# A change to a kernel

A Trainium2 kernel in Tile for eight cores. Each change is traced through the code before it is run; then its result is given, and at the end why.

## The inputs

The reference program's inputs, by name, type and shape, before any split over the cores:

~~~text
x: bfloat16 [8, 256, 64, 64]
L0_conv_w_q: bfloat16 [256, 256]
L0_conv_w_kv: bfloat16 [512, 256]
L0_conv_w_sr: bfloat16 [256, 256, 4, 4]
L0_conv_norm_g: bfloat16 [256]
L0_conv_norm_b: bfloat16 [256]
L0_conv_w_out: bfloat16 [256, 256]
L0_conv_gamma_s: bfloat16 [1]
L1_conv_w_qkv: bfloat16 [768, 256]
L1_conv_w_dw: bfloat16 [768, 1, 5, 5]
L1_conv_w_pw: bfloat16 [96, 8, 8]
L1_conv_w_proj: bfloat16 [256, 512]
L1_conv_bn_gamma: bfloat16 [256]
L1_conv_bn_beta: bfloat16 [256]
L1_conv_bn_mean: bfloat16 [256]
L1_conv_bn_var: bfloat16 [256]
~~~

## The kernel

This version passes the check below.

~~~python
from contextlib import ExitStack
import concourse.bass as bass
from concourse import mybir
BF = mybir.dt.bfloat16
F32 = mybir.dt.float32
A = mybir.AluOpType
AF = mybir.ActivationFunctionType
AX = mybir.AxisListType
N_CORES = 8
HEADS = 8
D = 32
SR_EPS = 1e-6
ATT_EPS = 1e-15
BN_EPS = 1e-6
PADW = 68
def input_shard_spec():
    return {"x": (("core_a", "core_b", "hbm"), None, None, None)}
class Kernel:
    def __init__(self, tc, ins, outs, es):
        self.tc, self.nc, self.ins, self.out, self.es = tc, tc.nc, ins, outs[0], es
        self.const = es.enter_context(tc.sbuf_pool(name="const", bufs=1))
        self.ps = es.enter_context(tc.psum_pool(name="ps", bufs=4))
    def P(self, dt=F32):
        n = 512 if dt == F32 else 1024
        return self.ps.tile([128, 2, n], dt, tag="P", name="P")
    def transpose_weight(self, src, n_ot, n_ct, dst, copy):
        nc = self.nc
        todo = [(ct, ot) for ct in range(n_ct) for ot in range(n_ot)]
        flat = dst.rearrange("p a b -> p (a b)")
        for s in range(0, len(todo), 16):
            part = todo[s : s + 16]
            p = self.P(BF)
            pf = p[:].rearrange("p a b -> p (a b)")
            for n, (ct, ot) in enumerate(part):
                nc.tensor.transpose(
                    pf[:, n * 128 : (n + 1) * 128], src(ot, ct), self.ident[:]
                )
            copy(flat[:, s * 128 : (s + len(part)) * 128], pf[:, : len(part) * 128])
    def build(self):
        tc, nc, ins = self.tc, self.nc, self.ins
        const = self.const
        V, S, G, T = nc.vector, nc.scalar, nc.gpsimd, nc.tensor
        S.preload_act_table_set("natural_log_exp_and_others")
        x = const.tile([128, 2, 4096], BF, name="x")
        xin = ins["x"].rearrange("b (t p) h w -> p t (b h w)", p=128)
        pro_es = ExitStack()
        pro = pro_es.enter_context(tc.sbuf_pool(name="pro", bufs=1))
        wsr_n = pro.tile([128, 2, 4096], BF, name="wsr_n")
        wsr_in = ins["L0_conv_w_sr"].rearrange("(t p) c a b -> p t (c a b)", p=128)
        for t in range(2):
            nc.sync.dma_start(out=wsr_n[:, t], in_=wsr_in[:, t])
            nc.sync.dma_start(out=x[:, t], in_=xin[:, t])
        wq_n = pro.tile([128, 2, 256], BF, name="wq_n")
        nc.scalar.dma_start(out=wq_n[:], in_=ins["L0_conv_w_q"].rearrange("(t p) c -> p t c", p=128))
        wkv_n = pro.tile([128, 4, 256], BF, name="wkv_n")
        nc.scalar.dma_start(out=wkv_n[:], in_=ins["L0_conv_w_kv"].rearrange("(t p) c -> p t c", p=128))
        wo_n = pro.tile([128, 2, 256], BF, name="wo_n")
        nc.scalar.dma_start(out=wo_n[:], in_=ins["L0_conv_w_out"].rearrange("(t p) c -> p t c", p=128))
        wp_n = pro.tile([128, 2, 512], BF, name="wp_n")
        nc.scalar.dma_start(out=wp_n[:], in_=ins["L1_conv_w_proj"].rearrange("(t p) c -> p t c", p=128))
        wz_n = pro.tile([128, 6, 256], BF, name="wz_n")
        dw = pro.tile([128, 6, 25], BF, name="dw")
        pw = pro.tile([128, 6, 8], BF, name="pw")
        wz_in = ins["L1_conv_w_qkv"].rearrange("(u n y d) c -> y u n d c", u=2, n=16, y=3)
        dw_in = ins["L1_conv_w_dw"].rearrange("(u n y d) o a b -> y u n d (o a b)", u=2, n=16, y=3)
        pw_in = ins["L1_conv_w_pw"].rearrange("(u n y) o i -> y u n o i", u=2, n=16)
        for y in range(3):
            for u in range(2):
                t = 2 * y + u
                nc.gpsimd.dma_start(out=wz_n[:, t], in_=wz_in[y, u])
                nc.gpsimd.dma_start(out=dw[:, t], in_=dw_in[y, u])
                nc.gpsimd.dma_start(out=pw[:, t], in_=pw_in[y, u])
        vecs = {}
        small = pro.tile([128, 7, 2], BF, name="small")
        for n, k in enumerate(["L0_conv_norm_g", "L0_conv_norm_b", "L1_conv_bn_gamma", "L1_conv_bn_beta", "L1_conv_bn_mean", "L1_conv_bn_var"]):
            nc.scalar.dma_start(out=small[:, n], in_=ins[k].rearrange("(t p) -> p t", p=128))
        nc.scalar.dma_start(out=small[:, 6, 0:1], in_=ins["L0_conv_gamma_s"].rearrange("(p o) -> p o", o=1).broadcast_to([128, 1]))
        smf = const.tile([128, 7, 2], F32, name="smf")
        V.tensor_copy(smf[:, 0:6], small[:, 0:6])
        V.tensor_copy(smf[:, 6, 0:1], small[:, 6, 0:1])
        ident = const.tile([128, 128], BF, name="ident")
        self.ident = ident
        G.memset(ident[:], 0.0)
        G.affine_select(out=ident[:], in_=ident[:], compare_op=A.not_equal, fill=1.0, base=0, pattern=[[-1, 128]], channel_multiplier=1)
        mask8 = const.tile([128, 16, 8], BF, name="mask8")
        G.memset(mask8[:], 1.0)
        G.affine_select(out=mask8[:], in_=mask8[:], compare_op=A.is_ge, fill=0.0, base=0, pattern=[[-8, 16], [0, 8]], channel_multiplier=1)
        G.affine_select(out=mask8[:], in_=mask8[:], compare_op=A.is_ge, fill=0.0, base=7, pattern=[[8, 16], [0, 8]], channel_multiplier=-1)
        mask8f = mask8[:].rearrange("p a b -> p (a b)")
        ones = const.tile([128, 32], BF, name="ones")
        G.memset(ones[:], 1.0)
        oh = const.tile([128, 2, 128], BF, name="oh")
        G.memset(oh[:], 0.0)
        for a in range(4):
            for g in range(2):
                G.affine_select(out=oh[:, g], in_=oh[:, g], compare_op=A.not_equal, fill=1.0, base=-(32 * a + g), pattern=[[0, 128]], channel_multiplier=1)
        fold = const.tile([128, 4, 32], BF, name="fold")
        G.memset(fold[:], 0.0)
        for a in range(-3, 4):
            G.affine_select(out=fold[:], in_=fold[:], compare_op=A.not_equal, fill=1.0, base=32 * a, pattern=[[-32, 4], [-1, 32]], channel_multiplier=1)
        eps_t = const.tile([128, 2], F32, name="eps_t")
        V.memset(eps_t[:, 0:1], ATT_EPS)
        V.memset(eps_t[:, 1:2], SR_EPS)
        mx = [const.tile([128, 128], BF, name=f"mx{i}") for i in range(2)]
        for m in mx:
            V.memset(m[:], 0.0)
        qp = const.tile([128, 6, PADW, PADW], BF, name="qp")
        for t in range(6):
            G.memset(qp[:, t, 0:2], 0.0)
            G.memset(qp[:, t, 66:68], 0.0)
            G.memset(qp[:, t, 2:66, 0:2], 0.0)
            G.memset(qp[:, t, 2:66, 66:68], 0.0)
        inv = const.tile([128, 2], F32, name="inv")
        bnb = const.tile([128, 2], F32, name="bnb")
        tmp = const.tile([128, 2], F32, name="tmp")
        V.tensor_scalar(tmp[:], smf[:, 5], BN_EPS, None, A.add)
        S.activation(tmp[:], tmp[:], AF.Ln)
        S.activation(tmp[:], tmp[:], AF.Exp, scale=-0.5)
        V.tensor_tensor(inv[:], smf[:, 2], tmp[:], A.mult)
        V.tensor_tensor(bnb[:], smf[:, 4], inv[:], A.mult)
        V.tensor_tensor(bnb[:], smf[:, 3], bnb[:], A.subtract)
        for t in range(2):
            V.tensor_scalar(wp_n[:, t], wp_n[:, t], inv[:, t : t + 1], None, A.mult)
            V.tensor_scalar(wo_n[:, t], wo_n[:, t], smf[:, 6, 0:1], None, A.mult)
        vcopy = lambda o, i: V.tensor_copy(o, i)
        scopy = lambda o, i: S.copy(o, i)
        wsrT = pro.tile([128, 32, 256], BF, name="wsrT")
        wsr_v = wsr_n[:].rearrange("p t (k c s) -> p t k s c", k=2, s=16)
        self.transpose_weight(lambda ot, k: wsr_v[:, ot, k // 16, k % 16], 2, 32, wsrT[:], vcopy)
        wqT = const.tile([128, 2, 256], BF, name="wqT")
        self.transpose_weight(lambda ot, ct: wq_n[:, ot, ct * 128 : (ct + 1) * 128], 2, 2, wqT[:], scopy)
        wkvT = const.tile([128, 2, 512], BF, name="wkvT")
        self.transpose_weight(lambda ot, ct: wkv_n[:, ot, ct * 128 : (ct + 1) * 128], 4, 2, wkvT[:], scopy)
        woT = const.tile([128, 2, 256], BF, name="woT")
        self.transpose_weight(lambda ot, ct: wo_n[:, ot, ct * 128 : (ct + 1) * 128], 2, 2, woT[:], scopy)
        wzT = const.tile([128, 2, 768], BF, name="wzT")
        self.transpose_weight(lambda ot, ct: wz_n[:, ot, ct * 128 : (ct + 1) * 128], 6, 2, wzT[:], scopy)
        wpT = const.tile([128, 4, 256], BF, name="wpT")
        self.transpose_weight(lambda ot, ct: wp_n[:, ot, ct * 128 : (ct + 1) * 128], 2, 4, wpT[:], scopy)
        wc = const.tile([128, 6, 25, 32], BF, name="wc")
        bd = pro.tile([128, 6, 128], BF, name="bd")
        V.tensor_tensor(
            bd[:].rearrange("p t (g i) -> p t g i", i=8),
            pw[:].unsqueeze(2).broadcast_to([128, 6, 16, 8]),
            mask8[:].unsqueeze(1).broadcast_to([128, 6, 16, 8]),
            A.mult,
        )
        pbd = self.P(BF)
        pbf = pbd[:].rearrange("p a b -> p (a b)")
        for t in range(6):
            T.transpose(pbf[:, t * 128 : (t + 1) * 128], bd[:, t], ident[:])
        bt = pro.tile([128, 6, 32], BF, name="bt")
        for i in range(4):
            V.tensor_copy(
                bt[32 * i : 32 * i + 32],
                pbf[32 * i : 32 * i + 32, : 6 * 128].rearrange("p (t k) -> p t k", t=6)[:, :, 32 * i : 32 * i + 32],
            )
        for t in range(6):
            G.tensor_tensor(
                wc[:, t],
                bt[:, t].unsqueeze(1).broadcast_to([128, 25, 32]),
                dw[:, t].unsqueeze(2).broadcast_to([128, 25, 32]),
                A.mult,
            )
        xs = x[:].rearrange("p t (h a w b) -> p t h a w b", h=16, a=4, b=4)
        xrT = pro.tile([128, 2, 256], BF, name="xrT")
        psr = self.P()
        for m in range(2):
            for k in range(32):
                ct, tap = k // 16, k % 16
                T.matmul(
                    psr[:, m, 0:256],
                    lhsT=wsrT[:, k, 128 * m : 128 * m + 128],
                    rhs=xs[:, ct, :, tap // 4, :, tap % 4],
                    start=(k == 0),
                    stop=(k == 31),
                )
        xrb = pro.tile([128, 2, 256], BF, name="xrb")
        S.copy(xrb[:], psr[:, :, 0:256])
        avg = pro.tile([128, 128], BF, name="avg")
        V.memset(avg[:], 1.0 / 256.0)
        pst_ = self.P()
        for m in range(2):
            T.matmul(pst_[:, 0, 0:256], lhsT=avg[:], rhs=xrb[:, m], start=(m == 0), stop=(m == 1))
        mu = pro.tile([128, 256], F32, name="mu")
        S.copy(mu[:], pst_[:, 0, 0:256])
        xc = pro.tile([128, 2, 256], F32, name="xc")
        V.tensor_tensor(xc[:], psr[:, :, 0:256], mu[:].unsqueeze(1).broadcast_to([128, 2, 256]), A.subtract)
        sq = pro.tile([128, 2, 256], BF, name="sq")
        V.tensor_tensor(sq[:], xc[:], xc[:], A.mult)
        for m in range(2):
            T.matmul(pst_[:, 1, 0:256], lhsT=avg[:], rhs=sq[:, m], start=(m == 0), stop=(m == 1))
        rs = pro.tile([128, 256], F32, name="rs")
        S.activation(rs[:], pst_[:, 1, 0:256], AF.Ln, bias=eps_t[:, 1:2])
        S.activation(rs[:], rs[:], AF.Exp, scale=-0.5)
        V.tensor_tensor(xc[:], xc[:], rs[:].unsqueeze(1).broadcast_to([128, 2, 256]), A.mult)
        for m in range(2):
            V.tensor_scalar(xrT[:, m], xc[:, m], smf[:, 0, m : m + 1], smf[:, 1, m : m + 1], A.mult, A.add)
        kT = const.tile([128, 2, 256], BF, name="kT")
        vv = const.tile([128, 2, 256], BF, name="vv")
        pk = self.P()
        for g in range(2):
            for ct in range(2):
                T.matmul(pk[:, g, 0:256], lhsT=wkvT[:, ct, g * 128 : (g + 1) * 128], rhs=xrT[:, ct], start=(ct == 0), stop=(ct == 1))
        V.tensor_scalar(kT[:], pk[:, :, 0:256], D ** -0.5, None, A.mult)
        pv = self.P()
        for jb in range(2):
            for ct in range(2):
                T.matmul(pv[:, jb, 0:256], lhsT=xrT[:, ct, jb * 128 : (jb + 1) * 128], rhs=wkvT[:, ct, 256:512], start=(ct == 0), stop=(ct == 1))
        V.tensor_copy(vv[:], pv[:, :, 0:256])
        pro_es.close()
        att_es = ExitStack()
        att = att_es.enter_context(tc.sbuf_pool(name="att", bufs=2))
        for ib in range(8):
            sl = slice(512 * ib, 512 * ib + 512)
            pq = self.P()
            for g in range(2):
                for ct in range(2):
                    T.matmul(pq[:, g], lhsT=wqT[:, ct, g * 128 : (g + 1) * 128], rhs=x[:, ct, sl], start=(ct == 0), stop=(ct == 1))
            q = att.tile([128, 2, 512], BF, name="q")
            V.tensor_copy(q[:], pq[:])
            pnm = self.P(BF)
            for c in range(4):
                m = mx[c % 2]
                for pr in range(2):
                    pm = self.P()
                    for g in range(2):
                        for a2 in range(2):
                            a = 2 * pr + a2
                            T.matmul(
                                pm[:, a2, 256 * g : 256 * g + 256],
                                lhsT=q[32 * a : 32 * a + 32, g, 128 * c : 128 * c + 128],
                                rhs=kT[32 * a : 32 * a + 32, g],
                                start=True,
                                stop=True,
                            )
                    V.tensor_reduce(
                        m[:].rearrange("p (a r) -> p a r", r=32)[:, 2 * pr : 2 * pr + 2, 0:2],
                        pm[:].rearrange("p a (g j) -> p a g j", g=2),
                        axis=AX.X,
                        op=A.max,
                    )
                T.transpose(pnm[:, 0, 128 * c : 128 * c + 128], m[:], ident[:])
            nm = att.tile([128, 512], BF, name="nm")
            V.tensor_scalar(nm[:], pnm[:, 0, 0:512], -1.0, None, A.mult)
            ao = att.tile([128, 2, 512], BF, name="ao")
            for g in range(2):
                pav = self.P()
                for jb in range(2):
                    for pr in range(2):
                        pst = self.P()
                        for a2 in range(2):
                            a = 2 * pr + a2
                            r = slice(32 * a, 32 * a + 32)
                            T.matmul(pst[:, a2], lhsT=kT[r, g, 128 * jb : 128 * jb + 128], rhs=q[r, g], start=True, stop=False)
                        for a2 in range(2):
                            a = 2 * pr + a2
                            r = slice(32 * a, 32 * a + 32)
                            T.matmul(pst[:, a2], lhsT=oh[r, g], rhs=nm[r], start=False, stop=True)
                        e = att.tile([128, 2, 512], BF, name="e", bufs=4)
                        S.activation(e[:], pst[:], AF.Exp)
                        for a2 in range(2):
                            a = 2 * pr + a2
                            r = slice(32 * a, 32 * a + 32)
                            h = 4 * g + a
                            T.matmul(pav[r, 0], lhsT=vv[:, jb, 32 * h : 32 * h + 32], rhs=e[:, a2], start=(jb == 0), stop=(jb == 1), skip_group_check=True)
                            T.matmul(pav[r, 1], lhsT=ones[:], rhs=e[:, a2], start=(jb == 0), stop=(jb == 1), skip_group_check=True)
                rc = att.tile([128, 512], F32, name="rc")
                S.activation(rc[:], pav[:, 1], AF.Ln)
                S.activation(rc[:], rc[:], AF.Exp, scale=-1.0)
                V.tensor_tensor(ao[:, g], pav[:, 0], rc[:], A.mult)
            po = self.P()
            for m in range(2):
                for g in range(2):
                    T.matmul(po[:, m], lhsT=woT[:, g, m * 128 : (m + 1) * 128], rhs=ao[:, g], start=(g == 0), stop=(g == 1))
            V.tensor_tensor(x[:, :, sl], po[:], x[:, :, sl], A.add)
            for t2 in range(3):
                pz = self.P()
                for t in (2 * t2, 2 * t2 + 1):
                    for ct in range(2):
                        T.matmul(pz[:, t % 2], lhsT=wzT[:, ct, t * 128 : (t + 1) * 128], rhs=x[:, ct, sl], start=(ct == 0), stop=(ct == 1))
                S.copy(
                    qp[:, 2 * t2 : 2 * t2 + 2, 2 + 8 * ib : 10 + 8 * ib, 2:66],
                    pz[:].rearrange("p t (h w) -> p t h w", w=64),
                )
        att_es.close()
        l1 = self.es.enter_context(tc.sbuf_pool(name="l1", bufs=1))
        rot = self.es.enter_context(tc.sbuf_pool(name="rot", bufs=2))
        kvr = l1.tile([128, 2, 132], F32, name="kvr")
        kva = l1.tile([128, 2, 32], F32, name="kva")
        V.memset(kvr[:], 0.0)
        V.memset(kva[:], 0.0)
        rq = l1.tile([128, 2, 4096], BF, name="rq")
        for u in range(2):
            for r in range(4):
                G.tensor_scalar(
                    rq[:, u, 1024 * r : 1024 * r + 1024].rearrange("p (h w) -> p h w", w=64),
                    qp[:, u, 2 + 16 * r : 18 + 16 * r, 2:66], 0.0, None, A.max,
                )
        qf = qp[:].rearrange("p t h w -> p t (h w)")
        for u in range(2):
            for c0 in range(0, 34, 8):
                n = min(8, 34 - c0)
                kvt = rot.tile([128, 2, 1024], BF, name="kvt")
                pt = self.P(BF)
                for y in range(2):
                    for c in range(n):
                        at = 2 * PADW + 128 * (c0 + c)
                        T.transpose(pt[:, y, 128 * c : 128 * c + 128], qf[:, 2 + 2 * y + u, at : at + 128], ident[:])
                V.tensor_scalar(kvt[:, 0, : 128 * n], pt[:, 0, : 128 * n], 0.0, None, A.max)
                V.tensor_copy(kvt[:, 1, : 128 * n], pt[:, 1, : 128 * n])
                pkv = self.P()
                for c in range(n):
                    cs = slice(128 * c, 128 * c + 128)
                    T.matmul(pkv[:, 0, 0:128], lhsT=kvt[:, 1, cs], rhs=kvt[:, 0, cs], start=(c == 0), stop=(c == n - 1))
                    T.matmul(pkv[:, 1, 0:1], lhsT=kvt[:, 0, cs], rhs=ones[:, 0:1], start=(c == 0), stop=(c == n - 1))
                V.tensor_tensor(kvr[:, u, 0:128], pkv[:, 0, 0:128], kvr[:, u, 0:128], A.add)
                V.tensor_tensor(kvr[:, u, 128:129], pkv[:, 1, 0:1], kvr[:, u, 128:129], A.add)
        aq = l1.tile([128, 2, 4, 2, 512], BF, name="aq")
        ksp = l1.tile([128, 2, 4, 2], F32, name="ksp")
        def conv(t, r, sink):
            pcs = [self.P(), self.P()]
            for tap in range(25):
                dy, dx = tap // 5, tap % 5
                for i in range(4):
                    for j in range(4):
                        row = 32 * r + 8 * j + dy
                        T.matmul(
                            pcs[i // 2][32 * j : 32 * j + 32, i % 2],
                            lhsT=wc[32 * i : 32 * i + 32, t, tap],
                            rhs=qp[32 * i : 32 * i + 32, t, row : row + 8, dx : dx + 64],
                            start=(tap == 0),
                            stop=(tap == 24),
                            skip_group_check=True,
                        )
            sink(pcs)
        for u in range(2):
            for r in range(2):
                kt = rot.tile([128, 4, 512], BF, name="kt")
                vt = rot.tile([128, 4, 512], BF, name="vt")
                def ksink(pcs):
                    kc = rot.tile([128, 4, 512], BF, name="kc")
                    for i in range(4):
                        S.activation(kc[:, i], pcs[i // 2][:, i % 2], AF.Relu, accum_out=ksp[:, u, i, r : r + 1])
                    for i in range(4):
                        V.transpose(kt[:, i], kc[:, i])
                def vsink(pcs):
                    vc = rot.tile([128, 4, 512], BF, name="vc")
                    for h in range(2):
                        S.copy(vc[:, 2 * h : 2 * h + 2], pcs[h][:])
                    for i in range(4):
                        V.transpose(vt[:, i], vc[:, i])
                conv(2 + u, r, ksink)
                conv(4 + u, r, vsink)
                pka = self.P()
                for i in range(4):
                    for pb in range(16):
                        T.matmul(
                            pka[32 * i : 32 * i + 32, 0, 0:32],
                            lhsT=vt[:, i, 32 * pb : 32 * pb + 32],
                            rhs=kt[:, i, 32 * pb : 32 * pb + 32],
                            start=(pb == 0),
                            stop=(pb == 15),
                            skip_group_check=True,
                        )
                V.tensor_tensor(kva[:, u], pka[:, 0, 0:32], kva[:, u], A.add)
        for u in range(2):
            for r in range(2):
                def qsink(pcs):
                    for h in range(2):
                        S.activation(aq[:, u, 2 * h : 2 * h + 2, r], pcs[h][:], AF.Relu)
                conv(u, r, qsink)
        kvm = l1.tile([128, 2, 128], BF, name="kvm")
        dnr = l1.tile([128, 2, 128], BF, name="dnr")
        for u in range(2):
            V.tensor_tensor(kvm[:, u], kvr[:, u, 0:128], mask8f, A.mult)
            V.tensor_scalar(dnr[:, u], mask8f, kvr[:, u, 128:129], None, A.mult)
        wmr = l1.tile([128, 2, 256], BF, name="wmr")
        pw_ = self.P()
        for u in range(2):
            T.matmul(pw_[:, u, 0:256], lhsT=kvm[:, u], rhs=wpT[:, u], start=True, stop=True)
        V.tensor_copy(wmr[:], pw_[:, :, 0:256])
        kam = l1.tile([128, 2, 4, 32], BF, name="kam")
        m8 = l1.tile([128, 32], BF, name="m8")
        for i in range(4):
            V.tensor_copy(m8[32 * i : 32 * i + 32], mask8f[32 * i : 32 * i + 32, 32 * i : 32 * i + 32])
        for u in range(2):
            V.tensor_tensor(
                kam[:, u],
                kva[:, u].unsqueeze(1).broadcast_to([128, 4, 32]),
                m8[:].unsqueeze(1).broadcast_to([128, 4, 32]),
                A.mult,
            )
        wma = l1.tile([128, 2, 4, 256], BF, name="wma")
        for i2 in range(2):
            for u in range(2):
                pa = self.P()
                for ii in range(2):
                    i = 2 * i2 + ii
                    r_ = slice(32 * i, 32 * i + 32)
                    T.matmul(pa[:, ii, 0:256], lhsT=kam[r_, u].rearrange("p j d -> p (j d)"), rhs=wpT[r_, 2 + u], start=True, stop=True)
                V.tensor_copy(wma[:, u, 2 * i2 : 2 * i2 + 2], pa[:, :, 0:256])
        ksb = l1.tile([128, 8], F32, name="ksb")
        ksh = l1.tile([128, 8], BF, name="ksh")
        ksl = l1.tile([128, 8], BF, name="ksl")
        V.tensor_tensor(ksb[:], ksp[:].rearrange("p u i r -> p (u i) r")[:, :, 0], ksp[:].rearrange("p u i r -> p (u i) r")[:, :, 1], A.add)
        V.tensor_copy(ksh[:], ksb[:])
        V.tensor_tensor(ksl[:], ksb[:], ksh[:], A.subtract)
        pks = self.P()
        foldf = fold[:].rearrange("p a b -> p (a b)")
        T.matmul(pks[:, 0, 0:8], lhsT=foldf, rhs=ksh[:], start=True, stop=False)
        T.matmul(pks[:, 0, 0:8], lhsT=foldf, rhs=ksl[:], start=False, stop=True)
        ks = l1.tile([128, 8], F32, name="ks")
        V.tensor_copy(ks[:], pks[:, 0, 0:8])
        dna = l1.tile([128, 8, 128], BF, name="dna")
        for b in range(8):
            V.tensor_scalar(dna[:, b], mask8f, ks[:, b : b + 1], None, A.mult)
        ydr = nc.dram_tensor("y_mine", [2, 128, 4096], BF)
        ya = nc.dram_tensor("y_all", [8, 2, 128, 4096], BF)
        aqf = aq[:].rearrange("p u i r n -> p (u i) r n")
        def recip(pd):
            l = rot.tile([128, 2, 512], F32, name="l")
            S.activation(l[:], pd[:], AF.Ln, bias=eps_t[:, 0:1])
            rr = rot.tile([128, 2, 512], BF, name="rr")
            S.activation(rr[:], l[:], AF.Exp, scale=-1.0)
            return rr
        for r in range(2):
            qa = rot.tile([128, 8, 512], BF, name="qa", bufs=1)
            for b2 in range(4):
                pd = self.P()
                for k in range(2):
                    b = 2 * b2 + k
                    T.matmul(pd[:, k], lhsT=dna[:, b], rhs=aqf[:, b, r], start=True, stop=True)
                rr = recip(pd)
                V.tensor_tensor(qa[:, 2 * b2 : 2 * b2 + 2], aqf[:, 2 * b2 : 2 * b2 + 2, r], rr[:], A.mult)
            qr = rot.tile([128, 2, 4, 512], BF, name="qr", bufs=1)
            for u in range(2):
                for j2 in range(2):
                    pd = self.P()
                    for k in range(2):
                        n = 2048 * r + 512 * (2 * j2 + k)
                        T.matmul(pd[:, k], lhsT=dnr[:, u], rhs=rq[:, u, n : n + 512], start=True, stop=True)
                    rr = recip(pd)
                    n = 2048 * r + 1024 * j2
                    V.tensor_tensor(qr[:, u, 2 * j2 : 2 * j2 + 2], rq[:, u, n : n + 1024].rearrange("p (k n) -> p k n", k=2), rr[:], A.mult)
            for m in range(2):
                py = [self.P(), self.P()]
                ms = slice(128 * m, 128 * m + 128)
                for u in range(2):
                    for j in range(4):
                        T.matmul(py[j // 2][:, j % 2], lhsT=wmr[:, u, ms], rhs=qr[:, u, j], start=(u == 0), stop=False)
                for b in range(8):
                    for j in range(4):
                        js = slice(32 * j, 32 * j + 32)
                        T.matmul(py[j // 2][:, j % 2], lhsT=wma[js, b // 4, b % 4, ms], rhs=qa[js, b], start=False, stop=(b == 7))
                for h in range(2):
                    n = 2048 * r + 1024 * h
                    y = rot.tile([128, 1024], BF, name="y")
                    V.scalar_tensor_tensor(y[:], py[h][:].rearrange("p a b -> p (a b)"), bnb[:, m : m + 1], x[:, m, n : n + 1024], A.add, A.add)
                    nc.sync.dma_start(out=ydr[m, :, n : n + 1024], in_=y[:])
        with tc.collective(replica_groups=[list(range(8))], shared_outs=[ya[:]], sems=1) as cc:
            (recv,) = cc.sems
            inc = cc.remote_dma_broadcast_einops(ya[:].rearrange("r m p n -> (r m p) n"), ydr[:].rearrange("m p n -> (m p) n"), remote_sem=recv, repeat="R a n -> S (R a) n")
            cc.wait_inc(recv, inc, acquire=[ya[:]])
        nc.sync.dma_start(out=self.out.rearrange("b c h w -> b (c h w)").rearrange("b (z k) -> (b z) k", z=16), in_=ya[:].rearrange("r m p n -> r (m p n)").rearrange("b (z k) -> (b z) k", z=16))
def kernel(tc, ins, outs):
    with ExitStack() as es:
        Kernel(tc, ins, outs, es).build()
~~~

## The check

Each version is built for the chip and then run in the instruction-level simulator with its race detector on. The run must end, and the outputs must be finite and agree with the reference within bounds. A version can fail by a data race, a semaphore race, a deadlock, NaN or inf, wrong values, a read of memory that it has not written, or a refusal by the build. The simulator fills memory that was never written with NaN and refuses most reads of bytes that still belong to an earlier tile. Tile gives a tile its slot at its first write; tiles of one tag take their slots in the order in which the code first writes them, while other ready work may be reordered; a deadlock over slots is found when the kernel is built.

## Change 1, to the kernel above

~~~diff
--- before.py
+++ after.py
@@ -1,6 +1,8 @@
 from contextlib import ExitStack
 import concourse.bass as bass
 from concourse import mybir
+from concourse.libnrt import CoreAddress
+from concourse.replica_groups import get_dma_mask_from_physical, logical_to_physical_core_id
 BF = mybir.dt.bfloat16
 F32 = mybir.dt.float32
 A = mybir.AluOpType
@@ -13,16 +15,21 @@
 ATT_EPS = 1e-15
 BN_EPS = 1e-6
 PADW = 68
+LOGIT_CAP = 30.0
 def input_shard_spec():
     return {"x": (("core_a", "core_b", "hbm"), None, None, None)}
 class Kernel:
     def __init__(self, tc, ins, outs, es):
         self.tc, self.nc, self.ins, self.out, self.es = tc, tc.nc, ins, outs[0], es
         self.const = es.enter_context(tc.sbuf_pool(name="const", bufs=1))
-        self.ps = es.enter_context(tc.psum_pool(name="ps", bufs=4))
-    def P(self, dt=F32):
+        self.ps = es.enter_context(tc.psum_pool(name="ps", bufs=2))
+        self.turn = 0
+    def P(self, dt=F32, tag=None):
         n = 512 if dt == F32 else 1024
-        return self.ps.tile([128, 2, n], dt, tag="P", name="P")
+        if tag is None:
+            tag = "MS"[self.turn % 2]
+            self.turn += 1
+        return self.ps.tile([128, 2, n], dt, tag=tag, name="P" + tag)
     def transpose_weight(self, src, n_ot, n_ct, dst, copy):
         nc = self.nc
         todo = [(ct, ot) for ct in range(n_ct) for ot in range(n_ot)]
@@ -36,6 +43,206 @@
                     pf[:, n * 128 : (n + 1) * 128], src(ot, ct), self.ident[:]
                 )
             copy(flat[:, s * 128 : (s + len(part)) * 128], pf[:, : len(part) * 128])
+    def attention_safe(self):
+        nc, x, qp, att = self.nc, self.x, self.qp, self.att
+        kT, vv, wqT, woT, wzT = self.kT, self.vv, self.wqT, self.woT, self.wzT
+        ones, oh, mx, ident = self.ones, self.oh, self.mx, self.ident
+        V, S, G, T = nc.vector, nc.scalar, nc.gpsimd, nc.tensor
+        for ib in range(8):
+            sl = slice(512 * ib, 512 * ib + 512)
+            pq = self.P(tag="M")
+            for g in range(2):
+                for ct in range(2):
+                    T.matmul(pq[:, g], lhsT=wqT[:, ct, g * 128 : (g + 1) * 128], rhs=x[:, ct, sl], start=(ct == 0), stop=(ct == 1))
+            q = att.tile([128, 2, 512], BF, name="q")
+            V.tensor_copy(q[:], pq[:])
+            pnm = self.P(BF, tag="M")
+            for c in range(4):
+                m = mx[c % 2]
+                for pr in range(2):
+                    pm = self.P(tag="S")
+                    for g in range(2):
+                        for a2 in range(2):
+                            a = 2 * pr + a2
+                            T.matmul(
+                                pm[:, a2, 256 * g : 256 * g + 256],
+                                lhsT=q[32 * a : 32 * a + 32, g, 128 * c : 128 * c + 128],
+                                rhs=kT[32 * a : 32 * a + 32, g],
+                                start=True,
+                                stop=True,
+                            )
+                    V.tensor_reduce(
+                        m[:].rearrange("p (a r) -> p a r", r=32)[:, 2 * pr : 2 * pr + 2, 0:2],
+                        pm[:].rearrange("p a (g j) -> p a g j", g=2),
+                        axis=AX.X,
+                        op=A.max,
+                    )
+                T.transpose(pnm[:, 0, 128 * c : 128 * c + 128], m[:], ident[:])
+            nm = att.tile([128, 512], BF, name="nm")
+            V.tensor_scalar(nm[:], pnm[:, 0, 0:512], -1.0, None, A.mult)
+            ao = att.tile([128, 2, 512], BF, name="ao")
+            for g in range(2):
+                pav = self.P(tag="M")
+                for jb in range(2):
+                    for pr in range(2):
+                        pst = self.P(tag="S")
+                        for a2 in range(2):
+                            a = 2 * pr + a2
+                            r = slice(32 * a, 32 * a + 32)
+                            T.matmul(pst[:, a2], lhsT=kT[r, g, 128 * jb : 128 * jb + 128], rhs=q[r, g], start=True, stop=False)
+                        for a2 in range(2):
+                            a = 2 * pr + a2
+                            r = slice(32 * a, 32 * a + 32)
+                            T.matmul(pst[:, a2], lhsT=oh[r, g], rhs=nm[r], start=False, stop=True)
+                        e = att.tile([128, 2, 512], BF, name="e", bufs=4)
+                        S.activation(e[:], pst[:], AF.Exp)
+                        for a2 in range(2):
+                            a = 2 * pr + a2
+                            r = slice(32 * a, 32 * a + 32)
+                            h = 4 * g + a
+                            T.matmul(pav[r, 0], lhsT=vv[:, jb, 32 * h : 32 * h + 32], rhs=e[:, a2], start=(jb == 0), stop=(jb == 1), skip_group_check=True)
+                            T.matmul(pav[r, 1], lhsT=ones[:], rhs=e[:, a2], start=(jb == 0), stop=(jb == 1), skip_group_check=True)
+                rc = att.tile([128, 512], F32, name="rc")
+                S.activation(rc[:], pav[:, 1], AF.Ln)
+                S.activation(rc[:], rc[:], AF.Exp, scale=-1.0)
+                V.tensor_tensor(ao[:, g], pav[:, 0], rc[:], A.mult)
+            po = self.P(tag="M")
+            for m in range(2):
+                for g in range(2):
+                    T.matmul(po[:, m], lhsT=woT[:, g, m * 128 : (m + 1) * 128], rhs=ao[:, g], start=(g == 0), stop=(g == 1))
+            V.tensor_tensor(x[:, :, sl], po[:], x[:, :, sl], A.add)
+            for t2 in range(3):
+                self.qkv(ib, t2, S.copy)
+    def qkv(self, ib, t2, copy):
+        T, x, qp, wzT = self.nc.tensor, self.x, self.qp, self.wzT
+        sl = slice(512 * ib, 512 * ib + 512)
+        pz = self.P(tag="M")
+        for t in (2 * t2, 2 * t2 + 1):
+            for ct in range(2):
+                T.matmul(pz[:, t % 2], lhsT=wzT[:, ct, t * 128 : (t + 1) * 128], rhs=x[:, ct, sl], start=(ct == 0), stop=(ct == 1))
+        copy(
+            qp[:, 2 * t2 : 2 * t2 + 2, 2 + 8 * ib : 10 + 8 * ib, 2:66],
+            pz[:].rearrange("p t (h w) -> p t h w", w=64),
+        )
+    def attention_fast(self):
+        nc, x, qp, att = self.nc, self.x, self.qp, self.att
+        kT, vv, wqT, woT = self.kT, self.vv, self.wqT, self.woT
+        V, S, G, T = nc.vector, nc.scalar, nc.gpsimd, nc.tensor
+        const, ones = self.const, self.ones
+        qmx = const.tile([128, 8, 2], F32, name="qmx")
+        kmx = const.tile([128, 2], F32, name="kmx")
+        V.tensor_reduce(kmx[:], kT[:], axis=AX.X, op=A.max, apply_absolute_value=True)
+        qs, es, aos, pavs = {}, {}, {}, {}
+        def proj_q(ib):
+            sl = slice(512 * ib, 512 * ib + 512)
+            pq = self.P(tag="M")
+            for g in range(2):
+                for ct in range(2):
+                    T.matmul(pq[:, g], lhsT=wqT[:, ct, g * 128 : (g + 1) * 128], rhs=x[:, ct, sl], start=(ct == 0), stop=(ct == 1))
+            q = qs[ib] = att.tile([128, 2, 512], BF, name="q")
+            V.tensor_copy(q[:], pq[:])
+            V.tensor_reduce(qmx[:, ib], q[:], axis=AX.X, op=A.max, apply_absolute_value=True)
+        def sim(n):
+            ib, g, jb = n // 4, n // 2 % 2, n % 2
+            q = qs[ib]
+            pst = [self.P(tag="S"), self.P(tag="S")]
+            for a in range(4):
+                r = slice(32 * a, 32 * a + 32)
+                T.matmul(pst[a // 2][:, a % 2], lhsT=kT[r, g, 128 * jb : 128 * jb + 128], rhs=q[r, g], start=True, stop=True)
+            es[n] = []
+            for h in range(2):
+                e = att.tile([128, 2, 512], BF, name="e", bufs=4)
+                S.activation(e[:], pst[h][:], AF.Exp)
+                es[n].append(e)
+        def av(n):
+            ib, g, jb = n // 4, n // 2 % 2, n % 2
+            if jb == 0:
+                pavs[0] = self.P(tag="M")
+            if n % 4 == 0:
+                aos[ib] = att.tile([128, 2, 512], BF, name="ao")
+            pav = pavs[0]
+            for w in range(2):
+                for a in range(4):
+                    r = slice(32 * a, 32 * a + 32)
+                    h = 4 * g + a
+                    T.matmul(pav[r, w], lhsT=ones[:] if w else vv[:, jb, 32 * h : 32 * h + 32], rhs=es[n][a // 2][:, a % 2], start=(jb == 0), stop=(jb == 1), skip_group_check=True)
+            del es[n]
+            if jb == 1:
+                rc = att.tile([128, 512], F32, name="rc")
+                S.activation(rc[:], pav[:, 1], AF.Ln)
+                S.activation(rc[:], rc[:], AF.Exp, scale=-1.0)
+                V.tensor_tensor(aos[ib][:, g], pav[:, 0], rc[:], A.mult)
+        def out(ib):
+            sl = slice(512 * ib, 512 * ib + 512)
+            po = self.P(tag="M")
+            for m in range(2):
+                for g in range(2):
+                    T.matmul(po[:, m], lhsT=woT[:, g, m * 128 : (m + 1) * 128], rhs=aos[ib][:, g], start=(g == 0), stop=(g == 1))
+            V.tensor_tensor(x[:, :, sl], po[:], x[:, :, sl], A.add)
+        def flag():
+            qm = const.tile([128, 2], F32, name="qm")
+            V.tensor_reduce(qm[:], qmx[:].rearrange("p b g -> p g b"), axis=AX.X, op=A.max)
+            V.tensor_tensor(qm[:], qm[:], kmx[:], A.mult)
+            pb = self.P(tag="M")
+            T.matmul(pb[0:1, 0, 0:128], lhsT=qm[:, 0:1], rhs=self.ident32[:], start=True, stop=True)
+            T.matmul(pb[0:1, 1, 0:128], lhsT=qm[:, 1:2], rhs=self.ident32[:], start=True, stop=True)
+            hb = const.tile([1, 2, 4], F32, name="hb")
+            V.tensor_reduce(hb[:], pb[0:1, :, 0:128].rearrange("p g (a c) -> p g a c", c=32), axis=AX.X, op=A.add)
+            ok = const.tile([1, 8], F32, name="ok")
+            V.tensor_scalar(ok[:], hb[:].rearrange("p g a -> p (g a)"), LOGIT_CAP, None, A.is_le)
+            oks = const.tile([1, 1], F32, name="oks")
+            V.tensor_reduce(oks[:], ok[:], axis=AX.X, op=A.min)
+            flg = const.tile([1, 1], mybir.dt.int32, name="flg")
+            V.tensor_scalar(flg[:], oks[:], -1.0, 1.0, A.mult, A.add)
+            return flg
+        proj_q(0)
+        sim(0)
+        flg = None
+        for n in range(32):
+            ib, s = n // 4, n % 4
+            if s == 2 and ib < 7:
+                proj_q(ib + 1)
+                if ib == 6:
+                    flg = flag()
+            if n < 31:
+                sim(n + 1)
+            av(n)
+            if s == 0 and ib >= 2:
+                self.qkv(ib - 2, 2, V.tensor_copy)
+            if s == 1 and ib >= 1:
+                out(ib - 1)
+            if s == 2 and ib >= 1:
+                self.qkv(ib - 1, 0, V.tensor_copy)
+            if s == 3 and ib >= 1:
+                self.qkv(ib - 1, 1, V.tensor_copy)
+        self.qkv(6, 2, V.tensor_copy)
+        out(7)
+        for t2 in range(3):
+            self.qkv(7, t2, S.copy if t2 == 1 else V.tensor_copy)
+        return nc.values_load(flg[:], min_val=0, max_val=1)
+    def gather(self, y, ya, outv):
+        tc, nc = self.tc, self.nc
+        with tc.collective(replica_groups=[list(range(N_CORES))], shared_outs=[ya[:]], sems=1) as cc:
+            for arm in tc.SwitchCoreId([mybir.EngineType.Pool], n=128):
+                rank = arm.logical % N_CORES
+                base = arm.logical - rank
+                dst = logical_to_physical_core_id(base, arm.node_id_4)
+                if rank != 0:
+                    mask = get_dma_mask_from_physical(int(arm) % 128, dst)
+                    peer = CoreAddress.from_physical(dst)
+                    for m in range(2):
+                        cc.remote_dma(
+                            ya[rank - 1, m], y[:, m], remote_sem=cc.sems[0],
+                            pid=peer.pnc, routing_id=peer.rid, dma_engine_mask=mask,
+                        )
+                else:
+                    cc.wait_entry_barrier(synchronizes=[ya[:]])
+                    n = 0
+                    for r in range(1, N_CORES):
+                        src = logical_to_physical_core_id(base + r, arm.node_id_4)
+                        n += bin(get_dma_mask_from_physical(src, int(arm) % 128)).count("1")
+                    cc.wait_inc(cc.sems[0], 2 * n, acquire=[ya[:]])
+        nc.sync.dma_start(out=outv.rearrange("b m p n -> (b m p) n"), in_=ya[:].rearrange("b m p n -> (b m p) n"))
     def build(self):
         tc, nc, ins = self.tc, self.nc, self.ins
         const = self.const
@@ -87,6 +294,9 @@
         G.affine_select(out=mask8[:], in_=mask8[:], compare_op=A.is_ge, fill=0.0, base=0, pattern=[[-8, 16], [0, 8]], channel_multiplier=1)
         G.affine_select(out=mask8[:], in_=mask8[:], compare_op=A.is_ge, fill=0.0, base=7, pattern=[[8, 16], [0, 8]], channel_multiplier=-1)
         mask8f = mask8[:].rearrange("p a b -> p (a b)")
+        ident32 = const.tile([128, 128], F32, name="ident32")
+        self.ident32 = ident32
+        V.tensor_copy(ident32[:], ident[:])
         ones = const.tile([128, 32], BF, name="ones")
         G.memset(ones[:], 1.0)
         oh = const.tile([128, 2, 128], BF, name="oh")
@@ -209,80 +419,16 @@
                 T.matmul(pv[:, jb, 0:256], lhsT=xrT[:, ct, jb * 128 : (jb + 1) * 128], rhs=wkvT[:, ct, 256:512], start=(ct == 0), stop=(ct == 1))
         V.tensor_copy(vv[:], pv[:, :, 0:256])
         pro_es.close()
+        self.x, self.xin, self.qp = x, xin, qp
+        self.kT, self.vv, self.wqT, self.woT, self.wzT = kT, vv, wqT, woT, wzT
+        self.ones, self.oh, self.mx = ones, oh, mx
         att_es = ExitStack()
-        att = att_es.enter_context(tc.sbuf_pool(name="att", bufs=2))
-        for ib in range(8):
-            sl = slice(512 * ib, 512 * ib + 512)
-            pq = self.P()
-            for g in range(2):
-                for ct in range(2):
-                    T.matmul(pq[:, g], lhsT=wqT[:, ct, g * 128 : (g + 1) * 128], rhs=x[:, ct, sl], start=(ct == 0), stop=(ct == 1))
-            q = att.tile([128, 2, 512], BF, name="q")
-            V.tensor_copy(q[:], pq[:])
-            pnm = self.P(BF)
-            for c in range(4):
-                m = mx[c % 2]
-                for pr in range(2):
-                    pm = self.P()
-                    for g in range(2):
-                        for a2 in range(2):
-                            a = 2 * pr + a2
-                            T.matmul(
-                                pm[:, a2, 256 * g : 256 * g + 256],
-                                lhsT=q[32 * a : 32 * a + 32, g, 128 * c : 128 * c + 128],
-                                rhs=kT[32 * a : 32 * a + 32, g],
-                                start=True,
-                                stop=True,
-                            )
-                    V.tensor_reduce(
-                        m[:].rearrange("p (a r) -> p a r", r=32)[:, 2 * pr : 2 * pr + 2, 0:2],
-                        pm[:].rearrange("p a (g j) -> p a g j", g=2),
-                        axis=AX.X,
-                        op=A.max,
-                    )
-                T.transpose(pnm[:, 0, 128 * c : 128 * c + 128], m[:], ident[:])
-            nm = att.tile([128, 512], BF, name="nm")
-            V.tensor_scalar(nm[:], pnm[:, 0, 0:512], -1.0, None, A.mult)
-            ao = att.tile([128, 2, 512], BF, name="ao")
-            for g in range(2):
-                pav = self.P()
-                for jb in range(2):
-                    for pr in range(2):
-                        pst = self.P()
-                        for a2 in range(2):
-                            a = 2 * pr + a2
-                            r = slice(32 * a, 32 * a + 32)
-                            T.matmul(pst[:, a2], lhsT=kT[r, g, 128 * jb : 128 * jb + 128], rhs=q[r, g], start=True, stop=False)
-                        for a2 in range(2):
-                            a = 2 * pr + a2
-                            r = slice(32 * a, 32 * a + 32)
-                            T.matmul(pst[:, a2], lhsT=oh[r, g], rhs=nm[r], start=False, stop=True)
-                        e = att.tile([128, 2, 512], BF, name="e", bufs=4)
-                        S.activation(e[:], pst[:], AF.Exp)
-                        for a2 in range(2):
-                            a = 2 * pr + a2
-                            r = slice(32 * a, 32 * a + 32)
-                            h = 4 * g + a
-                            T.matmul(pav[r, 0], lhsT=vv[:, jb, 32 * h : 32 * h + 32], rhs=e[:, a2], start=(jb == 0), stop=(jb == 1), skip_group_check=True)
-                            T.matmul(pav[r, 1], lhsT=ones[:], rhs=e[:, a2], start=(jb == 0), stop=(jb == 1), skip_group_check=True)
-                rc = att.tile([128, 512], F32, name="rc")
-                S.activation(rc[:], pav[:, 1], AF.Ln)
-                S.activation(rc[:], rc[:], AF.Exp, scale=-1.0)
-                V.tensor_tensor(ao[:, g], pav[:, 0], rc[:], A.mult)
-            po = self.P()
-            for m in range(2):
-                for g in range(2):
-                    T.matmul(po[:, m], lhsT=woT[:, g, m * 128 : (m + 1) * 128], rhs=ao[:, g], start=(g == 0), stop=(g == 1))
-            V.tensor_tensor(x[:, :, sl], po[:], x[:, :, sl], A.add)
-            for t2 in range(3):
-                pz = self.P()
-                for t in (2 * t2, 2 * t2 + 1):
-                    for ct in range(2):
-                        T.matmul(pz[:, t % 2], lhsT=wzT[:, ct, t * 128 : (t + 1) * 128], rhs=x[:, ct, sl], start=(ct == 0), stop=(ct == 1))
-                S.copy(
-                    qp[:, 2 * t2 : 2 * t2 + 2, 2 + 8 * ib : 10 + 8 * ib, 2:66],
-                    pz[:].rearrange("p t (h w) -> p t h w", w=64),
-                )
+        self.att = att_es.enter_context(tc.sbuf_pool(name="att", bufs=2))
+        bad = self.attention_fast()
+        with tc.If(bad != 0):
+            for t in range(2):
+                nc.sync.dma_start(out=x[:, t], in_=xin[:, t])
+            self.attention_safe()
         att_es.close()
         l1 = self.es.enter_context(tc.sbuf_pool(name="l1", bufs=1))
         rot = self.es.enter_context(tc.sbuf_pool(name="rot", bufs=2))
@@ -415,8 +561,8 @@
         dna = l1.tile([128, 8, 128], BF, name="dna")
         for b in range(8):
             V.tensor_scalar(dna[:, b], mask8f, ks[:, b : b + 1], None, A.mult)
-        ydr = nc.dram_tensor("y_mine", [2, 128, 4096], BF)
-        ya = nc.dram_tensor("y_all", [8, 2, 128, 4096], BF)
+        ya = [nc.dram_tensor(f"y_all{r}", [7, 2, 128, 2048], BF) for r in range(2)]
+        outv = self.out.rearrange("b (m p) h w -> b m p (h w)", p=128)
         aqf = aq[:].rearrange("p u i r n -> p (u i) r n")
         def recip(pd):
             l = rot.tile([128, 2, 512], F32, name="l")
@@ -424,6 +570,7 @@
             rr = rot.tile([128, 2, 512], BF, name="rr")
             S.activation(rr[:], l[:], AF.Exp, scale=-1.0)
             return rr
+        ys = [x[:, :, 2048 * r : 2048 * r + 2048] for r in range(2)]
         for r in range(2):
             qa = rot.tile([128, 8, 512], BF, name="qa", bufs=1)
             for b2 in range(4):
@@ -455,14 +602,10 @@
                         T.matmul(py[j // 2][:, j % 2], lhsT=wma[js, b // 4, b % 4, ms], rhs=qa[js, b], start=False, stop=(b == 7))
                 for h in range(2):
                     n = 2048 * r + 1024 * h
-                    y = rot.tile([128, 1024], BF, name="y")
-                    V.scalar_tensor_tensor(y[:], py[h][:].rearrange("p a b -> p (a b)"), bnb[:, m : m + 1], x[:, m, n : n + 1024], A.add, A.add)
-                    nc.sync.dma_start(out=ydr[m, :, n : n + 1024], in_=y[:])
-        with tc.collective(replica_groups=[list(range(8))], shared_outs=[ya[:]], sems=1) as cc:
-            (recv,) = cc.sems
-            inc = cc.remote_dma_broadcast_einops(ya[:].rearrange("r m p n -> (r m p) n"), ydr[:].rearrange("m p n -> (m p) n"), remote_sem=recv, repeat="R a n -> S (R a) n")
-            cc.wait_inc(recv, inc, acquire=[ya[:]])
-        nc.sync.dma_start(out=self.out.rearrange("b c h w -> b (c h w)").rearrange("b (z k) -> (b z) k", z=16), in_=ya[:].rearrange("r m p n -> r (m p n)").rearrange("b (z k) -> (b z) k", z=16))
+                    y = x[:, m, n : n + 1024]
+                    V.scalar_tensor_tensor(y, py[h][:].rearrange("p a b -> p (a b)"), bnb[:, m : m + 1], x[:, m, n : n + 1024], A.add, A.add)
+                nc.sync.dma_start(out=outv[0, m, :, 2048 * r : 2048 * r + 2048], in_=ys[r][:, m])
+            self.gather(ys[r], ya[r], outv[1:8, :, :, 2048 * r : 2048 * r + 2048])
 def kernel(tc, ins, outs):
     with ExitStack() as es:
         Kernel(tc, ins, outs, es).build()
~~~

### Trace

1. Hunks in order.
- Imports add `CoreAddress`, `get_dma_mask_from_physical`, `logical_to_physical_core_id`. `LOGIT_CAP = 30.0` is new.
- The PSUM pool goes from `bufs=4` on one tag to `bufs=2` on tags M and S. Untagged calls alternate by `self.turn`.
- `attention_safe` is the old loop with tags. `qkv` is its last part split out.
- `attention_fast` is a pipelined loop without the max, plus `flag()`. It adds tiles `qmx`, `kmx`, `qm`, `hb`, `ok`, `oks`, `flg`.
- `gather` sends to rank 0 by `remote_dma`, with one semaphore per collective.
- `build` adds `ident32`, the attributes, the fast call and `tc.If(bad != 0)`.
- The tail drops `ydr` and tile `y`. `ya` becomes two tensors [7,2,128,2048], and y is written into `x`.

2. PSUM total. A P tile is 2 x 512 F32 or 2 x 1024 BF, so 4 KiB or two banks. Two tags x 2 slots x 2 banks gives 8 banks, which is the whole of PSUM. SBUF growth is `ident32` (512 B per partition) and a few small tiles, while `y` goes away. No sum is needed.

3. Can the alternating tags starve outside attention? `psr` and `pst_` are consecutive, so one takes M and the other S, each with a second slot to spare. `conv` takes one of each. `pka` takes one, so the next pair comes in reversed order, still one of each. `py` is one M and one S after the eight `pd` tiles, which are read by `recip` before reuse. At most two tiles of one tag are needed together.

4. Tag M in the fast path. At n=0, `proj_q(0)` has already used one tile; `av(0)` opens `pav`, and no `qkv` or `out` follows. At n=1 `av(1)` finishes it. A middle trip is ib=3: n=12 opens `pav` and `qkv(1,2)` takes the second slot; n=13 closes `pav`, then `out(2)`. At n=14 `proj_q(4)` comes before `av(14)` opens the next `pav`, then `qkv(2,0)`; n=15 closes it, then `qkv(2,1)`. Between the two halves of a `pav` there is only one other M tile. At n=26 `proj_q(7)` and `pb` both precede the new `pav`. No cycle over slots.

5. Tag S and `e`. `sim(n+1)` takes two S tiles, each read by its own Exp. `e` has `bufs=4`: es[n] and es[n+1] fill it exactly, and `av(n)` releases two before `sim(n+2)`. `q` has two slots: q(ib+2) is first written at s==2 of ib+1, after the last `sim` of ib at n=4ib+2. `ao` has two: ao(ib+1) is written at s=1 just before `out(ib)` reads the other. All of these come out even.

6. Does every `qp` part get written after its x update? `out(ib-1)` is at s==1, `qkv(ib-1,0)` at s==2, `qkv(ib-1,1)` at s==3, `qkv(ib-2,2)` at the next s==0. That covers parts 0 and 1 for blocks 0..6 and part 2 for 0..5. The tail gives `qkv(6,2)`, `out(7)` and three parts for block 7, so 24 of 24 are done.

7. Two row tiles in one bank? In `sim`, a=0 and a=1 go to `[:, 0]` and `[:, 1]` of one tile, which are different banks; a=2 and a=3 go to the other tile. In `av` the r slices are separate quadrants. The Trainium skill's PSUM page makes `first_mm` clear per bank x quadrant, so the four jb=0 starts do not disturb each other.

8. `flag()`. `pb[0:1, 0, 0:128]` is qm.T @ ident32, which is one row of 128 values, and the second call uses another bank. Both operands are F32 in SBUF. `ident32` is written by `V.tensor_copy(ident32[:], ident[:])` after the affine_select. `hb` sums 32 partitions per head in F32: an upper bound on |logit|, since head a occupies partitions 32a..32a+31. All eight `qmx` columns exist, since `proj_q(7)` comes just before. `flg` is 1 - min(ok), so 1 when any bound is above 30. Under the cap exp stays below about 1.1e13, and 256 such terms are finite. If the cap is exceeded the fast path may write inf, but the branch reloads both halves of x and rewrites every interior of `qp`; the borders are untouched.

9. Inside the If, does slot use break? `pnm` holds one M while `pm` uses S; `pav` M with `pst` S. `pq` is released by the copy into `q`. The names `q`, `ao`, `e` and `rc` repeat the att tags with the same shapes, and nothing from the fast path is read later. The load of `flg` is through `nc.values_load`, whose code is not printed.

10. The tail. `V.scalar_tensor_tensor(y, ..., x[:, m, n : n + 1024], ...)` has equal input and output ranges, one PSUM operand and one SBUF tensor. Halves r=0 and r=1 are disjoint, so the sends of r=0 do not overlap later writes.

11. `gather` counts. Ranks 1..7 each issue two `remote_dma` into `ya[rank-1, m]`, 14 disjoint blocks of [128,2048] matching [7,2,128,2048]. Rank 0 waits for `2 * n`, n being the sum of mask bits over the seven sources with the same (src, dst) order as the senders. Each r has its own context and `ya`. Does a sender wait for rank 0's readiness? Only rank 0 calls `wait_entry_barrier`; what `cc.remote_dma` does on entry is not printed.

12. The final `nc.sync.dma_start(out=outv..., in_=ya[:])` stands outside the switch, so all eight cores run it. On rank 0 the wait with `acquire=[ya[:]]` comes first, and out[0] was written directly. On ranks 1..7 no line writes their own `ya`, so out[1:8] there holds fill. Does that count? The gather makes rank 0 the only full copy by construction; which cores' outputs are compared, and whether a DRAM-to-DRAM copy of fill is refused, is not printed.

13. Weighing. The slots, banks, coverage, flag and counts all close. The riskiest access is the copy of an unwritten `ya` on ranks 1..7, where no printed line closes it; if it counts, it would surface as an unwritten read or NaN. On rank 0 `cc.wait_inc(cc.sems[0], 2 * n, acquire=[ya[:]])` closes the same copy. The consistent rank-0 construction makes a pass the likelier forecast.

Verdict before the run: it passes the check (chance of passing: 64 in 100).

### Result

The version produced NaN or inf.

~~~text
concourse.bass_interp.WorkerFailure: Worker process crashed during simulation: 3 (exit code 1), 5 (exit code 1), 6 (exit code 1)
Worker 3 raised bass_rust.NonfiniteError: y_all0 has 3670016 nan elements, 100%
(The other workers' errors are in this exception's `raised`, and on stderr.)
~~~

## Trying a fix

Step 12 found this fault, and step 13 judged it harmless. `y_all0` is `ya[0]`, and 3670016 = 7 * 2 * 128 * 2048 is the whole tensor. Worker 3 has no writer for it, yet the copy below the switch reads it. The copy belongs in rank 0's arm, after `cc.wait_inc`, issued from Pool, the arm's one engine.

~~~diff
--- before.py
+++ after.py
@@ -243,5 +243,5 @@
                         n += bin(get_dma_mask_from_physical(src, int(arm) % 128)).count("1")
                     cc.wait_inc(cc.sems[0], 2 * n, acquire=[ya[:]])
-        nc.sync.dma_start(out=outv.rearrange("b m p n -> (b m p) n"), in_=ya[:].rearrange("b m p n -> (b m p) n"))
+                    nc.gpsimd.dma_start(out=outv.rearrange("b m p n -> (b m p) n"), in_=ya[:].rearrange("b m p n -> (b m p) n"))
     def build(self):
         tc, nc, ins = self.tc, self.nc, self.ins
~~~

Only rank 0 now reads `ya`, and a reader inside an arm waits for that arm's count, so both halves are complete when copied. Pool can issue a plain DMA between DRAM tensors. Two risks remain: ranks 1 to 7 leave `out[1:8]` unwritten, which fails if their outputs are compared, and the copy now stands inside the collective's context. The rank-0 construction makes the first unlikely. Chance of passing: 77 in 100.

The patched version failed with a semaphore race.

~~~text
concourse.bass_interp.WorkerRaceCondition: Worker process crashed during simulation: 1 (exit code 1)
Worker 1 raised bass_rust.SemaphoreRace: core 3 (I-9117) increments semaphore 255:monotonic_255 from 16 to 18 and is ordered neither after Pool (I-8697)'s wait for it >= 16 nor after core 6 (I-8686) (incremented it to 2), core 1 (I-8686) (incremented it to 4), core 5 (I-8686) (incremented it to 6), core 3 (I-8686) (incremented it to 8), core 0 (I-8686) (incremented it to 10), core 4 (I-8686) (incremented it to 12), core 7 (I-8686) (incremented it to 14), core 2 (I-8686) (incremented it to 16), which that wait counted: on hardware it may land first and be what that wait saw instead.
~~~

### A second try, on top of the first

The first fault is gone; another that it hid shows. Worker 1's Pool I-8697 waits for semaphore 255 to reach 16, to which each of eight cores adds 2 at I-8686. Core 3's I-9117 takes it to 18, so it is a second signal from core 3. `self.gather` runs for r=0 and r=1, and each opens a collective. Likely these are their entry signals, since the code that emits them is not printed. Nothing printed holds core 3's second signal behind worker 1's first barrier wait. It is ordered neither after worker 1's wait nor after all eight counted increments. Either that ordering or one barrier round would repair it. One collective over both halves supplies the latter, as in the version that passed, and keeps rank 0 as the receiver.

~~~diff
--- before.py
+++ after.py
@@ -562,5 +562,5 @@
         for b in range(8):
             V.tensor_scalar(dna[:, b], mask8f, ks[:, b : b + 1], None, A.mult)
-        ya = [nc.dram_tensor(f"y_all{r}", [7, 2, 128, 2048], BF) for r in range(2)]
+        ya = nc.dram_tensor("y_all", [7, 2, 128, 4096], BF)
         outv = self.out.rearrange("b (m p) h w -> b m p (h w)", p=128)
         aqf = aq[:].rearrange("p u i r n -> p (u i) r n")
@@ -606,5 +606,5 @@
                     V.scalar_tensor_tensor(y, py[h][:].rearrange("p a b -> p (a b)"), bnb[:, m : m + 1], x[:, m, n : n + 1024], A.add, A.add)
                 nc.sync.dma_start(out=outv[0, m, :, 2048 * r : 2048 * r + 2048], in_=ys[r][:, m])
-            self.gather(ys[r], ya[r], outv[1:8, :, :, 2048 * r : 2048 * r + 2048])
+        self.gather(x, ya, outv[1:8])
 def kernel(tc, ins, outs):
     with ExitStack() as es:
~~~

With one collective, no second round of signals can land beside the wait for 16. `ya[rank - 1, m]` and `x[:, m]` are both [128, 4096], each sender still issues two sends, and the awaited total stays 2 * n. Tile makes the sends wait for all writes of `x`. The risks are the receive count, which no run has reached yet, and outputs on ranks 1 to 7 that stay unwritten if they are compared. Chance of passing: 73 in 100.

The patched version passed the check.

The pass confirms both repairs together; the single collective was not tried alone, and nothing was run on a chip. It cures both faults but adds more order than needed: the first half's sends now wait for the second half's results, so the change's split gather and its possible overlap are given up. Calling the second signals entry signals was a guess at code that is not printed. "step 13 judged it harmless" is false: step 13 called the copy "the riskiest access".

## Why change 1 failed

The deciding rule for the first fault is in the check: never-written memory holds NaN, and NaN or a read of unwritten memory fails. `acquire=[ya[:]]` orders rank 0's copy and gives the other ranks no data. Before the change all cores copied `ya` too, but the broadcast with `repeat=` had filled every receiver's buffer.

The second fault has another rule. An increment that a wait for at least a count did not count is safe when it is ordered after that wait, or after all the increments that the wait counted. Separate `ya` buffers and separate `with` blocks do not supply either order. The kernel before the change opened one collective, so it had no second round.

To the first fault only the checker objects: on a chip, ranks 1 to 7 would copy leftover DRAM bytes into `out[1:8]`, which the passing version never writes there (not run). The second fault is one of order on the chip too: by the message, core 3's second increment may land first on hardware and let worker 1's wait pass before all eight counted signals are in.

The trace in hindsight. Step 12 found the first fault and step 13 weighed it wrongly. Step 12 leaves open "whether a DRAM-to-DRAM copy of fill is refused", but the check prints that a read of unwritten memory fails. Which outputs are compared does not matter to that read. The copy is certain on seven cores, yet step 13 preferred a pass because of the "consistent rank-0 construction".

Step 11 records that "Each r has its own context and `ya`" and does not ask whether the two contexts share a semaphore. The second run shows that question to be decisive: a later signal met an earlier wait. The patched version has one context.

Step 11 also says "Rank 0 waits for `2 * n`". `cc.wait_inc` only declares the count; it is the later copy of `ya` that waits. Step 12's "the wait with `acquire=[ya[:]]` comes first" needs the same reading, though rank 0's order holds. The slots in steps 2 to 5 and the 24 `qkv` parts in step 6 recount correctly.

To carry over. When a broadcast to all cores becomes sends to one core, check on each other core whether any remaining unguarded read of the receive buffer has a writer there; an unwritten read fails this check even where nobody compares the result. When one collective becomes two, check also, on every core, what orders the second round's signals after the first round's waits or after all the increments that those waits counted.
